# A change to a kernel

A Trainium2 kernel in Tile. Each change is traced through the code before it is run; then its result is given, and at the end why.

## The inputs

The reference program's inputs, by name, type and shape:

~~~text
x: float32 [32, 64, 256]
cond_1024: float32 [32, 256]
L0_cond_W: float32 [256, 512]
L0_cond_b: float32 [256]
L0_cond_alpha: float32 [256]
L0_ffn_W_A: float32 [8, 64, 256]
L0_ffn_W_B: float32 [8, 512, 64]
L0_ffn_W_up: float32 [8, 512, 256]
L0_ffn_W_down: float32 [8, 256, 512]
L1_cond_Wx: float32 [256, 256]
L1_cond_Wh: float32 [256, 256]
L1_cond_b: float32 [256]
L1_ffn_w1: float32 [1024, 256]
L1_ffn_w2: float32 [256, 1024]
~~~

## The kernel

This version passes the check below.

~~~python
from contextlib import ExitStack
import concourse.bass as bass
import concourse.tile as tile
from concourse import mybir
from concourse._compat import with_exitstack
from concourse.masks import make_identity
F32 = mybir.dt.float32
BF = mybir.dt.bfloat16
AF = mybir.ActivationFunctionType
ALU = mybir.AluOpType
AX = mybir.AxisListType
PSUM = bass.MemoryType.PSUM
P = 128
B, T, D = 32, 64, 256
KC = D // P
TB = 256
NB = B * T // TB
NS = TB // B
TT = TB // P
E, R, F = 8, 64, 512
FC = F // P
NER = E * R // P
HID = 1024
HC = HID // P
EPS = 1e-5
MAGIC = 1.5 * 2.0**23
BIG = 3.0e38
@with_exitstack
def two_layer_kernel(
    ctx: ExitStack,
    tc: tile.TileContext,
    x_tok: bass.AP,
    x_t: bass.AP,
    cond_t: bass.AP,
    w_c: bass.AP,
    b_c: bass.AP,
    alpha: bass.AP,
    w_a: bass.AP,
    w_b: bass.AP,
    w_up: bass.AP,
    w_dn: bass.AP,
    w_x: bass.AP,
    w_h: bass.AP,
    b_h: bass.AP,
    w1: bass.AP,
    w2: bass.AP,
    out: bass.AP,
):
    nc = tc.nc
    const = ctx.enter_context(tc.tile_pool(name="const", bufs=1))
    blk = ctx.enter_context(tc.tile_pool(name="blk", bufs=3))
    work = ctx.enter_context(tc.tile_pool(name="work", bufs=3))
    small = ctx.enter_context(tc.tile_pool(name="small", bufs=4))
    ps_s = ctx.enter_context(tc.tile_pool(name="ps_s", bufs=1, space=PSUM))
    ps_gu = ctx.enter_context(tc.tile_pool(name="ps_gu", bufs=2, space=PSUM))
    ps_y = ctx.enter_context(tc.tile_pool(name="ps_y", bufs=2, space=PSUM))
    ps_m = ctx.enter_context(tc.tile_pool(name="ps_m", bufs=2, space=PSUM))
    def load(ap, tag, eng=None):
        t = const.tile(list(ap.shape), F32, tag=tag, name=tag)
        (eng or nc.sync).dma_start(out=t, in_=ap)
        return t
    xT, xtok = {}, {}
    def load_xT(k):
        xT[k] = blk.tile([P, KC, TB], F32, tag="xT", name=f"xT{k}")
        nc.sync.dma_start(out=xT[k], in_=x_t[:, k])
    def load_xtok(k):
        xtok[k] = blk.tile([P, TT, D], F32, tag="xtok", name=f"xtok{k}")
        nc.sync.dma_start(out=xtok[k], in_=x_tok[:, k])
    wc = load(w_c, "wc")
    load_xT(0)
    condT = load(cond_t, "condT", nc.gpsimd)
    bc = load(b_c, "bc", nc.gpsimd)
    al = load(alpha, "al", nc.gpsimd)
    wa = load(w_a, "wa")
    load_xT(1)
    wb = load(w_b, "wb")
    load_xtok(0)
    wup = const.tile([P, E, KC, F], F32, tag="wup", name="wup")
    wdn = const.tile([P, E, FC, D], F32, tag="wdn", name="wdn")
    for e in range(E):
        nc.sync.dma_start(out=wup[:, e], in_=w_up[:, e])
        nc.sync.dma_start(out=wdn[:, e], in_=w_dn[:, e])
    wx = load(w_x, "wx", nc.gpsimd)
    wh = load(w_h, "wh", nc.gpsimd)
    bh = load(b_h, "bh", nc.gpsimd)
    w1f = load(w1, "w1f", nc.gpsimd)
    w2f = load(w2, "w2f", nc.gpsimd)
    ident = const.tile([P, P], F32, tag="ident", name="ident")
    make_identity(nc, ident)
    ident_b = const.tile([P, P], BF, tag="identb", name="ident_b")
    nc.vector.tensor_copy(ident_b, ident)
    ones = const.tile([P, TB], F32, tag="ones", name="ones")
    nc.gpsimd.memset(ones, 1.0)
    half = const.tile([P, TT, 2], F32, tag="half", name="half")
    nc.gpsimd.memset(half, 0.5)
    ind = const.tile([P, NER, E], F32, tag="ind", name="ind")
    nc.gpsimd.memset(ind, 0.0)
    for c in range(NER):
        nc.gpsimd.memset(ind[0:R, c, 2 * c : 2 * c + 1], 1.0)
        nc.gpsimd.memset(ind[R:P, c, 2 * c + 1 : 2 * c + 2], 1.0)
    eid = const.tile([P, TT, E], F32, tag="eid", name="eid")
    for e in range(E):
        nc.gpsimd.memset(eid[:, :, e : e + 1], float(e - E))
    leak1 = const.tile([P, KC], F32, tag="leak1", name="leak1")
    nc.vector.tensor_scalar(leak1, al, -1.0, 1.0, ALU.mult, ALU.add)
    leak = const.tile([P, KC, B], F32, tag="leak", name="leak")
    nc.vector.tensor_copy(leak, leak1.unsqueeze(2).to_broadcast([P, KC, B]))
    hs, hs2 = {}, {}
    def prefill(pst, w, w0, bias, src):
        for c in range(KC):
            cols = slice(c * P, (c + 1) * P)
            nc.tensor.matmul(
                pst[:, c, :], bias[0:1, cols], ones[0:1, :],
                start=(c == 0), stop=False, skip_group_check=True,
            )
            for kc in range(KC):
                nc.tensor.matmul(
                    pst[:, c, :], w[:, w0 + kc, cols], src[:, kc, :],
                    start=False, stop=(kc == KC - 1), skip_group_check=True,
                )
    def recur(pst, w, hp, t):
        s = slice(t * B, (t + 1) * B)
        for c in range(KC):
            for kc in range(KC):
                nc.tensor.matmul(
                    pst[:, c, s], w[:, kc, c * P : (c + 1) * P], hp[:, kc, :],
                    start=False, stop=(kc == KC - 1), skip_group_check=True,
                )
    def scan1(k):
        pst = ps_s.tile([P, KC, TB], F32, tag="s1", name=f"s1_{k}")
        prefill(pst, wc, KC, bc, xT[k])
        hs[k] = blk.tile([P, KC, TB], F32, tag="hs", name=f"hs{k}")
        for t in range(NS):
            s = slice(t * B, (t + 1) * B)
            if t:
                hp = hs[k][:, :, (t - 1) * B : t * B]
            else:
                hp = hs[k - 1][:, :, TB - B : TB] if k else condT
            v = small.tile([P, KC, B], F32, tag="v", name="v")
            nc.gpsimd.tensor_tensor(v, hp, leak, ALU.mult)
            recur(pst, wc, hp, t)
            g = small.tile([P, KC, B], F32, tag="g", name="g")
            nc.scalar.activation(g, pst[:, :, s], AF.Sigmoid)
            gz = small.tile([P, KC, B], F32, tag="gz", name="gz")
            nc.vector.tensor_tensor(gz, g, xT[k][:, :, s], ALU.mult)
            pre = small.tile([P, KC, B], F32, tag="pre", name="pre")
            nc.vector.tensor_tensor(pre, gz, v, ALU.add)
            nc.scalar.activation(hs[k][:, :, s], pre, AF.Tanh)
            yield
    ghT, wts = {}, {}
    def route(k):
        ghT[k] = blk.tile([P, NER, TB], F32, tag="ghT", name=f"ghT{k}", bufs=2)
        sq = blk.tile([P, NER, TB], F32, tag="sq", name=f"sq{k}", bufs=1)
        for h in range(NER // 2):
            pg = ps_m.tile([P, 2, TB], F32, tag="m", name="pg")
            for j in range(2):
                c = 2 * h + j
                for kc in range(KC):
                    nc.tensor.matmul(
                        pg[:, j, :], wa[:, kc, c * P : (c + 1) * P], hs[k][:, kc, :],
                        start=(kc == 0), stop=(kc == KC - 1),
                    )
            two = slice(2 * h, 2 * h + 2)
            nc.vector.tensor_copy(ghT[k][:, two, :], pg)
            nc.scalar.activation(sq[:, two, :], ghT[k][:, two, :], AF.Square)
            yield
        pss = ps_m.tile([P, TT, E], F32, tag="m", name="pss")
        for tt in range(TT):
            for c in range(NER):
                nc.tensor.matmul(
                    pss[:, tt, :], sq[:, c, tt * P : (tt + 1) * P], ind[:, c, :],
                    start=(c == 0), stop=(c == NER - 1),
                )
        sc = small.tile([P, TT, E], F32, tag="sc", name="sc")
        nc.vector.tensor_copy(sc, pss)
        yield
        top = small.tile([P, TT, 2], F32, tag="top", name="top")
        sels = []
        for i in range(2):
            mx = top[:, :, i : i + 1]
            nc.vector.tensor_reduce(mx, sc, AX.X, ALU.max)
            eq = small.tile([P, TT, E], F32, tag="eq", name="eq")
            nc.vector.tensor_tensor(eq, sc, mx.to_broadcast([P, TT, E]), ALU.is_equal)
            cand = small.tile([P, TT, E], F32, tag="cand", name="cand")
            nc.vector.tensor_tensor(cand, eq, eid, ALU.mult)
            first = small.tile([P, TT, 1], F32, tag="first", name="first")
            nc.vector.tensor_reduce(first, cand, AX.X, ALU.min)
            sel = small.tile([P, TT, E], F32, tag=f"sel{i}", name="sel")
            nc.vector.tensor_tensor(sel, eid, first.to_broadcast([P, TT, E]), ALU.is_equal)
            sels.append(sel)
            if i == 0:
                rest = small.tile([P, TT, E], F32, tag="rest", name="rest")
                nc.vector.scalar_tensor_tensor(rest, sel, -BIG, sc, ALU.mult, ALU.add)
                sc = rest
        root = small.tile([P, TT, 2], F32, tag="root", name="root")
        nc.gpsimd.tensor_tensor(root, top, half, ALU.pow)
        dif = small.tile([P, TT, 2], F32, tag="dif", name="dif")
        nc.vector.tensor_tensor(dif[:, :, 0:1], root[:, :, 0:1], root[:, :, 1:2], ALU.subtract)
        nc.vector.tensor_tensor(dif[:, :, 1:2], root[:, :, 1:2], root[:, :, 0:1], ALU.subtract)
        pr = small.tile([P, TT, 2], F32, tag="pr", name="pr")
        nc.scalar.activation(pr, dif, AF.Sigmoid)
        ws = []
        for i in range(2):
            w = small.tile([P, TT, E], F32, tag=f"w{i}", name="w")
            nc.vector.tensor_tensor(
                w, sels[i], pr[:, :, i : i + 1].to_broadcast([P, TT, E]), ALU.mult
            )
            ws.append(w)
        wts[k] = blk.tile([P, TT, E], F32, tag="wts", name=f"wts{k}")
        nc.vector.tensor_tensor(wts[k], ws[0], ws[1], ALU.add)
        yield
    acc = {}
    def experts(k):
        acc[k] = blk.tile([P, TT, D], F32, tag="acc", name=f"acc{k}")
        py = [None] * E
        def up(u):
            e, f = divmod(u, FC)
            cols = slice(f * P, (f + 1) * P)
            rows = slice((e % 2) * R, (e % 2 + 1) * R)
            gu = ps_gu.tile([P, 2, TB], F32, tag="gu", name="gu")
            for kc in range(KC):
                nc.tensor.matmul(
                    gu[:, 1, :], wup[:, e, kc, cols], hs[k][:, kc, :],
                    start=(kc == 0), stop=(kc == KC - 1),
                )
            nc.tensor.matmul(
                gu[:, 0, :], wb[rows, e // 2, cols], ghT[k][rows, e // 2, :],
                start=True, stop=True,
            )
            sg = work.tile([P, TB], F32, tag="sg", name="sg")
            nc.scalar.activation(sg, gu[:, 0, :], AF.Sigmoid)
            sl = work.tile([P, TB], F32, tag="sl", name="sl")
            nc.vector.tensor_tensor(sl, sg, gu[:, 0, :], ALU.mult)
            a = work.tile([P, TB], F32, tag="a", name="a")
            nc.vector.tensor_tensor(a, sl, gu[:, 1, :], ALU.mult)
            return a
        def down(u, a):
            e, f = divmod(u, FC)
            if f == 0:
                py[e] = ps_y.tile([P, TT, D], F32, tag="y", name="y")
            for tt in range(TT):
                nc.tensor.matmul(
                    py[e][:, tt, :], a[:, tt * P : (tt + 1) * P], wdn[:, e, f, :],
                    start=(f == 0 and tt == 0), stop=(f == FC - 1), skip_group_check=True,
                )
            if f == FC - 1:
                for tt in range(TT):
                    nc.vector.scalar_tensor_tensor(
                        acc[k][:, tt, :], py[e][:, tt, :], wts[k][:, tt, e : e + 1],
                        acc[k][:, tt, :] if e else xtok[k][:, tt, :],
                        ALU.mult, ALU.add,
                    )
        a = up(0)
        for u in range(E * FC):
            nxt = up(u + 1) if u + 1 < E * FC else None
            down(u, a)
            a = nxt
            yield
    def scan2(k):
        xn = work.tile([P, KC, TB], F32, tag="xn", name="xn", bufs=2)
        pt = ps_m.tile([P, KC, TB], F32, tag="m", name="pt")
        for c in range(KC):
            for tt in range(TT):
                nc.tensor.transpose(
                    pt[:, c, tt * P : (tt + 1) * P], acc[k][:, tt, c * P : (c + 1) * P], ident
                )
        nc.vector.tensor_copy(xn, pt)
        pst = ps_s.tile([P, KC, TB], F32, tag="s2", name=f"s2_{k}")
        prefill(pst, wx, 0, bh, xn)
        hs2[k] = blk.tile([P, KC, TB], F32, tag="hs2", name=f"hs2_{k}")
        yield
        for t in range(NS):
            s = slice(t * B, (t + 1) * B)
            if t:
                hp = hs2[k][:, :, (t - 1) * B : t * B]
            else:
                hp = hs2[k - 1][:, :, TB - B : TB] if k else condT
            recur(pst, wh, hp, t)
            nc.scalar.activation(hs2[k][:, :, s], pst[:, :, s], AF.Tanh)
            yield
    wq, ws_ = {}, {}
    def quant_w(name, src):
        n1, n2 = src.shape[1], src.shape[2]
        part = small.tile([P, 1], F32, tag="part", name="part")
        nc.vector.tensor_reduce(part, src, AX.XY, ALU.add, apply_absolute_value=True)
        pm = ps_m.tile([P, 1], F32, tag="m", name="pm")
        nc.tensor.matmul(pm, ones[:, 0:P], part, start=True, stop=True)
        s = const.tile([P, 1], F32, tag=f"s_{name}", name=f"s_{name}")
        nc.vector.tensor_scalar(s, pm, 1.0 / (P * n1 * n2), EPS, ALU.mult, ALU.max)
        inv = small.tile([P, 1], F32, tag="inv", name="inv")
        nc.vector.reciprocal(inv, s)
        q = const.tile([P, n1, n2], BF, tag=f"q_{name}", name=f"q_{name}")
        nc.vector.tensor_scalar(src, src, inv, 1.0, ALU.mult, ALU.min)
        nc.vector.tensor_scalar(src, src, -1.0, MAGIC, ALU.max, ALU.add)
        nc.vector.tensor_scalar(q, src, -MAGIC, None, ALU.add)
        wq[name], ws_[name] = q, s
    def quant_x(src, n, s_w, tag):
        am = small.tile([P, 1], F32, tag=f"am{tag}", name="am")
        nc.vector.tensor_reduce(am, src, AX.X, ALU.max, apply_absolute_value=True)
        nc.vector.tensor_scalar(am, am, EPS, None, ALU.max)
        sc = small.tile([P, 1], F32, tag=f"qs{tag}", name="qs")
        nc.vector.reciprocal(sc, am)
        nc.vector.tensor_scalar(sc, sc, 127.0, None, ALU.mult)
        dq = small.tile([P, 1], F32, tag=f"dq{tag}", name="dq")
        nc.vector.tensor_scalar(dq, am, 1.0 / 127.0, s_w, ALU.mult, ALU.mult)
        r = work.tile([P, n], F32, tag=f"r{tag}", name="r", bufs=2)
        nc.vector.tensor_scalar(r, src, sc, MAGIC, ALU.mult, ALU.add)
        q = work.tile([P, n], BF, tag=f"q{tag}", name="q", bufs=2)
        nc.vector.tensor_scalar(q, r, -MAGIC, 127.0, ALU.add, ALU.min)
        return q, dq
    def turn(q, n, tag):
        pt = ps_m.tile([P, n, P], BF, tag="m", name="ptb")
        for c in range(n):
            nc.tensor.transpose(pt[:, c, :], q[:, c * P : (c + 1) * P], ident_b)
        qT = work.tile([P, n, P], BF, tag=f"qT{tag}", name="qT", bufs=2)
        nc.vector.tensor_scalar(qT, pt, -128.0, None, ALU.max)
        return qT
    def ffn2(k):
        q1T, dq1, h1 = [], [], []
        for tt in range(TT):
            pt = ps_m.tile([P, D], F32, tag="m", name="ph")
            for c in range(KC):
                nc.tensor.transpose(
                    pt[:, c * P : (c + 1) * P], hs2[k][:, c, tt * P : (tt + 1) * P], ident
                )
            q, dq = quant_x(pt, D, ws_["w1"], "a")
            dq1.append(dq)
            yield
            q1T.append(turn(q, KC, "a"))
            yield
        for tt in range(TT):
            h = work.tile([P, HID], F32, tag="h1", name="h1", bufs=2)
            for o in range(HID // 512):
                cols = slice(o * 512, (o + 1) * 512)
                pm = ps_m.tile([P, 512], F32, tag="m", name="pm1")
                for kc in range(KC):
                    nc.tensor.matmul(
                        pm, q1T[tt][:, kc, :], wq["w1"][:, kc, cols],
                        start=(kc == 0), stop=(kc == KC - 1),
                    )
                nc.scalar.activation(h[:, cols], pm, AF.Gelu, scale=dq1[tt])
            h1.append(h)
        yield
        for tt in range(TT):
            q, dq2 = quant_x(h1[tt], HID, ws_["w2"], "b")
            yield
            q2T = turn(q, HC, "b")
            yield
            po = ps_m.tile([P, D], F32, tag="m", name="po")
            for c in range(HC):
                nc.tensor.matmul(
                    po, q2T[:, c, :], wq["w2"][:, c, :],
                    start=(c == 0), stop=(c == HC - 1),
                )
            o = work.tile([P, D], F32, tag="o", name="o")
            nc.vector.scalar_tensor_tensor(o, po, dq2, acc[k][:, tt, :], ALU.mult, ALU.add)
            r0 = k * TB + tt * P
            nc.sync.dma_start(out=out[r0 : r0 + P, :], in_=o)
            yield
    def run(*gens):
        for g in gens:
            for _ in g:
                pass
    def chain(*gens):
        for g in gens:
            yield from g
    run(scan1(0), route(0))
    quant_w("w1", w1f)
    quant_w("w2", w2f)
    for k in range(NB):
        if k + 2 < NB:
            load_xT(k + 2)
        if k + 1 < NB:
            load_xtok(k + 1)
        ahead = chain(scan1(k + 1), route(k + 1)) if k + 1 < NB else iter(())
        behind = chain(scan2(k - 1), ffn2(k - 1)) if k else iter(())
        for u, _ in enumerate(experts(k)):
            if u % 2 == 0:
                next(ahead, None)
            else:
                next(behind, None)
            if u >= 20:
                next(behind, None)
        run(ahead, behind)
    run(scan2(NB - 1), ffn2(NB - 1))
def _layouts(i):
    def split(a, n):
        return a.reshape(n, P, *a.shape[1:]).swapaxes(0, 1)
    xs = i["x"].transpose(1, 0, 2).reshape(B * T, D)
    return {
        "x_tok": xs.reshape(NB, TT, P, D).transpose(2, 0, 1, 3),
        "x_t": xs.reshape(NB, TB, KC, P).transpose(3, 0, 2, 1),
        "cond_t": split(i["cond_1024"].T, KC),
        "w_c": split(i["L0_cond_W"].T, 2 * KC),
        "b_c": i["L0_cond_b"].reshape(1, D),
        "alpha": i["L0_cond_alpha"].reshape(KC, P).T,
        "w_a": split(i["L0_ffn_W_A"].reshape(E * R, D).T, KC),
        "w_b": i["L0_ffn_W_B"].reshape(E // 2, 2, F, R).transpose(1, 3, 0, 2).reshape(P, E // 2, F),
        "w_up": i["L0_ffn_W_up"].reshape(E, F, KC, P).transpose(3, 0, 2, 1),
        "w_dn": i["L0_ffn_W_down"].reshape(E, D, FC, P).transpose(3, 0, 2, 1),
        "w_x": split(i["L1_cond_Wx"], KC),
        "w_h": split(i["L1_cond_Wh"], KC),
        "b_h": i["L1_cond_b"].reshape(1, D),
        "w1": split(i["L1_ffn_w1"].T, KC),
        "w2": split(i["L1_ffn_w2"].T, HC),
    }
def kernel(**inputs):
    import numpy as _np
    import concourse.bacc as _bacc
    import concourse.tile as _tile
    from concourse.bass_utils import run_bass_kernel_spmd as _run
    nc = _bacc.Bacc("TRN2", target_bir_lowering=False, num_devices=1)
    arrays, args = {}, []
    for name, a in _layouts({k: _np.asarray(v) for k, v in inputs.items()}).items():
        a = _np.ascontiguousarray(a)
        arrays[f"in_{name}_dram"] = a
        args.append(nc.dram_tensor(f"in_{name}_dram", a.shape, F32, kind="ExternalInput").ap())
    args.append(nc.dram_tensor("out_dram", (B * T, D), F32, kind="ExternalOutput").ap())
    with _tile.TileContext(nc) as tc:
        two_layer_kernel(tc, *args)
    r = _run(nc, [arrays], core_ids=[0])
    got = r.results[0]["out_dram"]
    return _np.ascontiguousarray(got.reshape(T, B, D).transpose(1, 0, 2))
~~~

## The check

Each version is built for the chip and then run in the instruction-level simulator with its race detector on. The run must end, and the outputs must be finite and agree with the reference within bounds. A version can fail by a data race, a semaphore race, a deadlock, NaN or inf, wrong values, a read of memory that it has not written, or a refusal by the build. The simulator fills memory that was never written with NaN and refuses most reads of bytes that still belong to an earlier tile. Tile gives a tile its slot at its first write; tiles of one tag take their slots in the order in which the code first writes them, while other ready work may be reordered; a deadlock over slots is found when the kernel is built. The race detector takes semaphore waits and drains, with what follows from them, as order. Queue order serves between TensorE's matmuls and transposes, except in the row-tile case below; on another engine it does not order a compute instruction's write after an earlier compute instruction's read, whatever the distance. It also counts as data races, when nothing orders them, two engines on one PSUM bank and 32-partition quadrant, reads included; two matmuls from different row tiles of one tiling mode into one bank and quadrant; and two Pool instructions in which different Q7 cores both read or both write the same 16 partitions, the cores being counted from each operand's start partition. A wait on an engine's compute instruction covers its earlier compute instructions. Most reads of SBUF or PSUM bytes last written under another tensor's name are refused, padding included.

## Change 1, to the kernel above

~~~diff
--- before.py
+++ after.py
@@ -6,10 +6,14 @@
 from concourse.masks import make_identity
 F32 = mybir.dt.float32
 BF = mybir.dt.bfloat16
+I32 = mybir.dt.int32
+U32 = mybir.dt.uint32
 AF = mybir.ActivationFunctionType
 ALU = mybir.AluOpType
 AX = mybir.AxisListType
 PSUM = bass.MemoryType.PSUM
+DRAM = bass.MemoryType.DRAM
+SP = mybir.EngineType.SP
 P = 128
 B, T, D = 32, 64, 256
 KC = D // P
@@ -19,12 +23,15 @@
 TT = TB // P
 E, R, F = 8, 64, 512
 FC = F // P
-NER = E * R // P
+REG = B * T
+NT = (2 * B * T - E) // P + E
+ROWS = (E + 1) * REG
+WBC = F // 2
+WAC = KC * P
 HID = 1024
 HC = HID // P
 EPS = 1e-5
 MAGIC = 1.5 * 2.0**23
-BIG = 3.0e38
 @with_exitstack
 def two_layer_kernel(
     ctx: ExitStack,
@@ -48,13 +55,16 @@
 ):
     nc = tc.nc
     const = ctx.enter_context(tc.tile_pool(name="const", bufs=1))
+    keep = ctx.enter_context(tc.tile_pool(name="keep", bufs=1))
     blk = ctx.enter_context(tc.tile_pool(name="blk", bufs=3))
     work = ctx.enter_context(tc.tile_pool(name="work", bufs=3))
     small = ctx.enter_context(tc.tile_pool(name="small", bufs=4))
+    wts_p = ctx.enter_context(tc.tile_pool(name="wts_p", bufs=3))
+    dram = ctx.enter_context(tc.tile_pool(name="dram", bufs=1, space=DRAM))
     ps_s = ctx.enter_context(tc.tile_pool(name="ps_s", bufs=1, space=PSUM))
-    ps_gu = ctx.enter_context(tc.tile_pool(name="ps_gu", bufs=2, space=PSUM))
-    ps_y = ctx.enter_context(tc.tile_pool(name="ps_y", bufs=2, space=PSUM))
-    ps_m = ctx.enter_context(tc.tile_pool(name="ps_m", bufs=2, space=PSUM))
+    ps_g = ctx.enter_context(tc.tile_pool(name="ps_g", bufs=1, space=PSUM))
+    ps_u = ctx.enter_context(tc.tile_pool(name="ps_u", bufs=1, space=PSUM))
+    ps_m = ctx.enter_context(tc.tile_pool(name="ps_m", bufs=4, space=PSUM))
     def load(ap, tag, eng=None):
         t = const.tile(list(ap.shape), F32, tag=tag, name=tag)
         (eng or nc.sync).dma_start(out=t, in_=ap)
@@ -63,48 +73,63 @@
     def load_xT(k):
         xT[k] = blk.tile([P, KC, TB], F32, tag="xT", name=f"xT{k}")
         nc.sync.dma_start(out=xT[k], in_=x_t[:, k])
-    def load_xtok(k):
-        xtok[k] = blk.tile([P, TT, D], F32, tag="xtok", name=f"xtok{k}")
-        nc.sync.dma_start(out=xtok[k], in_=x_tok[:, k])
     wc = load(w_c, "wc")
     load_xT(0)
     condT = load(cond_t, "condT", nc.gpsimd)
     bc = load(b_c, "bc", nc.gpsimd)
     al = load(alpha, "al", nc.gpsimd)
+    load_xT(1)
     wa = load(w_a, "wa")
-    load_xT(1)
-    wb = load(w_b, "wb")
-    load_xtok(0)
-    wup = const.tile([P, E, KC, F], F32, tag="wup", name="wup")
-    wdn = const.tile([P, E, FC, D], F32, tag="wdn", name="wdn")
-    for e in range(E):
-        nc.sync.dma_start(out=wup[:, e], in_=w_up[:, e])
-        nc.sync.dma_start(out=wdn[:, e], in_=w_dn[:, e])
-    wx = load(w_x, "wx", nc.gpsimd)
-    wh = load(w_h, "wh", nc.gpsimd)
-    bh = load(b_h, "bh", nc.gpsimd)
-    w1f = load(w1, "w1f", nc.gpsimd)
-    w2f = load(w2, "w2f", nc.gpsimd)
+    wx = load(w_x, "wx")
+    wh = load(w_h, "wh")
+    bh = load(b_h, "bh")
+    w1f = load(w1, "w1f")
+    w2f = load(w2, "w2f")
     ident = const.tile([P, P], F32, tag="ident", name="ident")
     make_identity(nc, ident)
     ident_b = const.tile([P, P], BF, tag="identb", name="ident_b")
     nc.vector.tensor_copy(ident_b, ident)
     ones = const.tile([P, TB], F32, tag="ones", name="ones")
     nc.gpsimd.memset(ones, 1.0)
-    half = const.tile([P, TT, 2], F32, tag="half", name="half")
+    ones_b = const.tile([P, P], BF, tag="onesb", name="ones_b")
+    nc.gpsimd.memset(ones_b, 1.0)
+    before_f = const.tile([P, P], F32, tag="before_f", name="before_f")
+    nc.gpsimd.affine_select(
+        out=before_f, in_=ones[:, 0:P], pattern=[[1, P]], compare_op=ALU.is_gt,
+        fill=0.0, base=0, channel_multiplier=-1,
+    )
+    before = const.tile([P, P], BF, tag="before", name="before")
+    nc.vector.tensor_copy(before, before_f)
+    half = const.tile([P, 2], F32, tag="half", name="half")
     nc.gpsimd.memset(half, 0.5)
-    ind = const.tile([P, NER, E], F32, tag="ind", name="ind")
-    nc.gpsimd.memset(ind, 0.0)
-    for c in range(NER):
-        nc.gpsimd.memset(ind[0:R, c, 2 * c : 2 * c + 1], 1.0)
-        nc.gpsimd.memset(ind[R:P, c, 2 * c + 1 : 2 * c + 2], 1.0)
-    eid = const.tile([P, TT, E], F32, tag="eid", name="eid")
+    eid = const.tile([P, E], F32, tag="eid", name="eid")
+    ebase = const.tile([P, E], F32, tag="ebase", name="ebase")
     for e in range(E):
-        nc.gpsimd.memset(eid[:, :, e : e + 1], float(e - E))
+        nc.gpsimd.memset(eid[:, e : e + 1], float(e))
+        nc.gpsimd.memset(ebase[:, e : e + 1], float(e * REG))
+    tno = const.tile([1, NT], F32, tag="tno", name="tno")
+    for i in range(NT):
+        nc.gpsimd.memset(tno[:, i : i + 1], float(i))
     leak1 = const.tile([P, KC], F32, tag="leak1", name="leak1")
     nc.vector.tensor_scalar(leak1, al, -1.0, 1.0, ALU.mult, ALU.add)
     leak = const.tile([P, KC, B], F32, tag="leak", name="leak")
     nc.vector.tensor_copy(leak, leak1.unsqueeze(2).to_broadcast([P, KC, B]))
+    xg_rows = dram.tile([ROWS, D], F32, tag="xg_rows", name="xg_rows")
+    yg_rows = dram.tile([ROWS, D], F32, tag="yg_rows", name="yg_rows")
+    w_ab = dram.tile([E, P, WBC + WAC], F32, tag="w_ab", name="w_ab")
+    for par in range(2):
+        for h in range(2):
+            nc.scalar.dma_start(
+                out=w_ab[par::2, h * R : (h + 1) * R, 0:WBC].rearrange("q r f -> r q f"),
+                in_=w_b[par * R : (par + 1) * R, :, h * WBC : (h + 1) * WBC],
+            )
+    for kc in range(KC):
+        for h in range(2):
+            c0 = WBC + kc * P + h * R
+            nc.scalar.dma_start(
+                out=w_ab[:, :, c0 : c0 + R].rearrange("e p r -> p e r"),
+                in_=wa[:, kc, :].rearrange("p (e r) -> p e r", e=E),
+            )
     hs, hs2 = {}, {}
     def prefill(pst, w, w0, bias, src):
         for c in range(KC):
@@ -147,114 +172,218 @@
             nc.vector.tensor_tensor(pre, gz, v, ALU.add)
             nc.scalar.activation(hs[k][:, :, s], pre, AF.Tanh)
             yield
-    ghT, wts = {}, {}
+    taken = keep.tile([P, E], BF, tag="taken", name="taken")
+    nc.gpsimd.memset(taken, 0.0)
+    slots, wts = {}, {}
+    scatters = []
     def route(k):
-        ghT[k] = blk.tile([P, NER, TB], F32, tag="ghT", name=f"ghT{k}", bufs=2)
-        sq = blk.tile([P, NER, TB], F32, tag="sq", name=f"sq{k}", bufs=1)
-        for h in range(NER // 2):
-            pg = ps_m.tile([P, 2, TB], F32, tag="m", name="pg")
-            for j in range(2):
-                c = 2 * h + j
-                for kc in range(KC):
-                    nc.tensor.matmul(
-                        pg[:, j, :], wa[:, kc, c * P : (c + 1) * P], hs[k][:, kc, :],
-                        start=(kc == 0), stop=(kc == KC - 1),
-                    )
-            two = slice(2 * h, 2 * h + 2)
-            nc.vector.tensor_copy(ghT[k][:, two, :], pg)
-            nc.scalar.activation(sq[:, two, :], ghT[k][:, two, :], AF.Square)
-            yield
-        pss = ps_m.tile([P, TT, E], F32, tag="m", name="pss")
         for tt in range(TT):
-            for c in range(NER):
-                nc.tensor.matmul(
-                    pss[:, tt, :], sq[:, c, tt * P : (tt + 1) * P], ind[:, c, :],
-                    start=(c == 0), stop=(c == NER - 1),
-                )
-        sc = small.tile([P, TT, E], F32, tag="sc", name="sc")
-        nc.vector.tensor_copy(sc, pss)
-        yield
-        top = small.tile([P, TT, 2], F32, tag="top", name="top")
-        sels = []
-        for i in range(2):
-            mx = top[:, :, i : i + 1]
-            nc.vector.tensor_reduce(mx, sc, AX.X, ALU.max)
-            eq = small.tile([P, TT, E], F32, tag="eq", name="eq")
-            nc.vector.tensor_tensor(eq, sc, mx.to_broadcast([P, TT, E]), ALU.is_equal)
-            cand = small.tile([P, TT, E], F32, tag="cand", name="cand")
-            nc.vector.tensor_tensor(cand, eq, eid, ALU.mult)
-            first = small.tile([P, TT, 1], F32, tag="first", name="first")
-            nc.vector.tensor_reduce(first, cand, AX.X, ALU.min)
-            sel = small.tile([P, TT, E], F32, tag=f"sel{i}", name="sel")
-            nc.vector.tensor_tensor(sel, eid, first.to_broadcast([P, TT, E]), ALU.is_equal)
-            sels.append(sel)
-            if i == 0:
-                rest = small.tile([P, TT, E], F32, tag="rest", name="rest")
-                nc.vector.scalar_tensor_tensor(rest, sel, -BIG, sc, ALU.mult, ALU.add)
-                sc = rest
-        root = small.tile([P, TT, 2], F32, tag="root", name="root")
-        nc.gpsimd.tensor_tensor(root, top, half, ALU.pow)
-        dif = small.tile([P, TT, 2], F32, tag="dif", name="dif")
-        nc.vector.tensor_tensor(dif[:, :, 0:1], root[:, :, 0:1], root[:, :, 1:2], ALU.subtract)
-        nc.vector.tensor_tensor(dif[:, :, 1:2], root[:, :, 1:2], root[:, :, 0:1], ALU.subtract)
-        pr = small.tile([P, TT, 2], F32, tag="pr", name="pr")
-        nc.scalar.activation(pr, dif, AF.Sigmoid)
-        ws = []
-        for i in range(2):
-            w = small.tile([P, TT, E], F32, tag=f"w{i}", name="w")
-            nc.vector.tensor_tensor(
-                w, sels[i], pr[:, :, i : i + 1].to_broadcast([P, TT, E]), ALU.mult
-            )
-            ws.append(w)
-        wts[k] = blk.tile([P, TT, E], F32, tag="wts", name=f"wts{k}")
-        nc.vector.tensor_tensor(wts[k], ws[0], ws[1], ALU.add)
-        yield
-    acc = {}
-    def experts(k):
-        acc[k] = blk.tile([P, TT, D], F32, tag="acc", name=f"acc{k}")
-        py = [None] * E
-        def up(u):
-            e, f = divmod(u, FC)
-            cols = slice(f * P, (f + 1) * P)
-            rows = slice((e % 2) * R, (e % 2 + 1) * R)
-            gu = ps_gu.tile([P, 2, TB], F32, tag="gu", name="gu")
+            n = k * TT + tt
+            cols = slice(tt * P, (tt + 1) * P)
+            pg = ps_m.tile([P, E * R], F32, tag="m", name="pg")
             for kc in range(KC):
                 nc.tensor.matmul(
-                    gu[:, 1, :], wup[:, e, kc, cols], hs[k][:, kc, :],
+                    pg, hs[k][:, kc, cols], wa[:, kc, :],
                     start=(kc == 0), stop=(kc == KC - 1),
                 )
+            sq = work.tile([P, E, R], F32, tag="sq", name="sq", bufs=2)
+            nc.scalar.activation(sq, pg.rearrange("p (e r) -> p e r", e=E), AF.Square)
+            sc = small.tile([P, E], F32, tag="sc", name="sc")
+            nc.vector.tensor_reduce(sc, sq, AX.X, ALU.add)
+            yield
+            pt = ps_m.tile([P, D], F32, tag="m", name="pth")
+            for c in range(KC):
+                nc.tensor.transpose(pt[:, c * P : (c + 1) * P], hs[k][:, c, cols], ident)
+            htok = work.tile([P, D], F32, tag="htok", name="htok")
+            nc.scalar.activation(htok, pt, AF.Copy)
+            top = small.tile([P, E], F32, tag="top", name="top")
+            nc.vector.max(top, sc)
+            best = small.tile([P, E], U32, tag="best", name="best")
+            nc.vector.max_index(best, top, sc)
+            bestf = small.tile([P, 2], F32, tag="bestf", name="bestf")
+            nc.vector.tensor_copy(bestf, best[:, 0:2])
+            sel = small.tile([P, 2, E], F32, tag="sel", name="sel")
+            for i in range(2):
+                nc.vector.tensor_scalar(sel[:, i, :], eid, bestf[:, i : i + 1], None, ALU.is_equal)
+            both = small.tile([P, E], BF, tag="both", name="both")
+            nc.vector.tensor_tensor(both, sel[:, 0, :], sel[:, 1, :], ALU.add)
+            pr = ps_m.tile([P, E], F32, tag="m", name="prk")
+            nc.tensor.matmul(pr, before, both, start=True, stop=False)
+            nc.tensor.matmul(pr, ones_b, taken, start=False, stop=True)
+            nc.vector.tensor_tensor(taken, taken, both, ALU.add)
+            yield
+            row = small.tile([P, E], F32, tag="row", name="row")
+            nc.vector.tensor_tensor(row, pr, ebase, ALU.add)
+            mine = small.tile([P, 2, E], F32, tag="mine", name="mine")
+            for i in range(2):
+                nc.vector.tensor_tensor(mine[:, i, :], sel[:, i, :], row, ALU.mult)
+            slot = small.tile([P, 2], F32, tag="slot", name="slot")
+            nc.vector.tensor_reduce(slot, mine, AX.X, ALU.add)
+            slots[n] = keep.tile([P, 2], I32, tag=f"slots{n}", name=f"slots{n}")
+            nc.vector.tensor_copy(slots[n], slot)
+            for i in range(2):
+                s = nc.gpsimd.indirect_dma_start(
+                    out=xg_rows[:, :],
+                    out_offset=bass.IndirectOffsetOnAxis(ap=slots[n][:, i : i + 1], axis=0),
+                    in_=htok[:, :], in_offset=None,
+                    bounds_check=E * REG - 1, oob_is_err=True,
+                )
+                for other in scatters:
+                    tc.declare_no_dep(s.ins, other.ins, reason="rows of their own")
+                scatters.append(s)
+            root = small.tile([P, 2], F32, tag="root", name="root")
+            nc.gpsimd.tensor_tensor(root, top[:, 0:2], half, ALU.pow)
+            dif = small.tile([P, 2], F32, tag="dif", name="dif")
+            nc.vector.tensor_tensor(dif[:, 0:1], root[:, 0:1], root[:, 1:2], ALU.subtract)
+            nc.vector.tensor_tensor(dif[:, 1:2], root[:, 1:2], root[:, 0:1], ALU.subtract)
+            wts[n] = keep.tile([P, 2], F32, tag=f"wts{n}", name=f"wts{n}")
+            nc.scalar.activation(wts[n], dif, AF.Sigmoid)
+            yield
+    table = keep.tile([1, 2, NT], I32, tag="table", name="table")
+    def make_table():
+        pc = ps_m.tile([P, E], F32, tag="m", name="pc")
+        nc.tensor.matmul(pc, ones_b, taken, start=True, stop=True)
+        te = small.tile([1, E], F32, tag="te", name="te")
+        nc.vector.tensor_scalar(te, pc[0:1, :], 1.0 / P, 0.5 - 0.5 / P, ALU.mult, ALU.add)
+        nc.vector.tensor_scalar(te, te, MAGIC, -MAGIC, ALU.add, ALU.add)
+        cum = small.tile([1, E], F32, tag="cum", name="cum")
+        nc.vector.tensor_tensor_scan(cum, te, te, 0.0, ALU.bypass, ALU.add)
+        step = small.tile([1, E], F32, tag="step", name="step")
+        nc.vector.tensor_scalar(step, te, -float(P), float(REG), ALU.mult, ALU.add)
+        past = small.tile([1, NT, E], F32, tag="past", name="past")
+        nc.vector.tensor_tensor(
+            past, cum.unsqueeze(1).to_broadcast([1, NT, E]),
+            tno.unsqueeze(2).to_broadcast([1, NT, E]), ALU.is_le,
+        )
+        tab = small.tile([1, 2, NT], F32, tag="tab", name="tab")
+        nc.vector.tensor_reduce(tab[:, 0, :], past, AX.X, ALU.add)
+        nc.vector.tensor_tensor(past, past, step.unsqueeze(1).to_broadcast([1, NT, E]), ALU.mult)
+        nc.vector.tensor_reduce(tab[:, 1, :], past, AX.X, ALU.add)
+        nc.vector.scalar_tensor_tensor(
+            tab[:, 1, :], tno, float(P), tab[:, 1, :], ALU.mult, ALU.add
+        )
+        nc.vector.tensor_scalar(tab[:, 0, :], tab[:, 0, :], float(E - 1), None, ALU.min)
+        nc.vector.tensor_copy(table, tab)
+    row_of, wab, wue, wde, xg, xgT, ghT, aT, ys = {}, {}, {}, {}, {}, {}, {}, {}, {}
+    stores = []
+    def t_load(i):
+        e_i = nc.values_load(
+            table[0:1, 0, i : i + 1], [SP], min_val=0, max_val=E - 1,
+            skip_runtime_bounds_check_because="held to E - 1 when the table is made",
+        )
+        row_of[i] = nc.values_load(
+            table[0:1, 1, i : i + 1], [SP], min_val=0, max_val=ROWS - P,
+            skip_runtime_bounds_check_because="tiles start in a region or in the spare one",
+        )
+        xg[i] = work.tile([P, D], F32, tag="xg", name=f"xg{i}")
+        nc.sync.dma_start(out=xg[i], in_=xg_rows[bass.ds(row_of[i], P), :])
+        wab[i] = wts_p.tile([P, WBC + WAC], F32, tag="wab", name=f"wab{i}")
+        nc.sync.dma_start(out=wab[i], in_=w_ab[bass.ds(e_i, 1)].rearrange("o p c -> (o p) c"))
+        wue[i] = wts_p.tile([P, KC, F], F32, tag="wue", name=f"wue{i}")
+        nc.sync.dma_start(out=wue[i], in_=w_up[:, bass.ds(e_i, 1)].rearrange("p o k f -> p (o k) f"))
+        wde[i] = wts_p.tile([P, FC, D], F32, tag="wde", name=f"wde{i}")
+        nc.sync.dma_start(out=wde[i], in_=w_dn[:, bass.ds(e_i, 1)].rearrange("p o c d -> p (o c) d"))
+    def t_turn(i):
+        pt = ps_m.tile([P, KC, P], F32, tag="m", name="ptx")
+        for c in range(KC):
+            nc.tensor.transpose(pt[:, c, :], xg[i][:, c * P : (c + 1) * P], ident)
+        xgT[i] = work.tile([P, KC, P], F32, tag="xgT", name=f"xgT{i}")
+        nc.vector.tensor_copy(xgT[i], pt)
+    def t_gh(i):
+        pt = ps_m.tile([P, P], F32, tag="m", name="pgh")
+        for kc in range(KC):
             nc.tensor.matmul(
-                gu[:, 0, :], wb[rows, e // 2, cols], ghT[k][rows, e // 2, :],
-                start=True, stop=True,
+                pt, wab[i][:, WBC + kc * P : WBC + (kc + 1) * P], xgT[i][:, kc, :],
+                start=(kc == 0), stop=(kc == KC - 1),
             )
-            sg = work.tile([P, TB], F32, tag="sg", name="sg")
-            nc.scalar.activation(sg, gu[:, 0, :], AF.Sigmoid)
-            sl = work.tile([P, TB], F32, tag="sl", name="sl")
-            nc.vector.tensor_tensor(sl, sg, gu[:, 0, :], ALU.mult)
-            a = work.tile([P, TB], F32, tag="a", name="a")
-            nc.vector.tensor_tensor(a, sl, gu[:, 1, :], ALU.mult)
-            return a
-        def down(u, a):
-            e, f = divmod(u, FC)
-            if f == 0:
-                py[e] = ps_y.tile([P, TT, D], F32, tag="y", name="y")
-            for tt in range(TT):
+        ghT[i] = work.tile([P, P], F32, tag="ghT", name=f"ghT{i}")
+        nc.vector.tensor_copy(ghT[i], pt)
+    sls = {}
+    def t_g(i):
+        g = ps_g.tile([P, 2, F], F32, tag="g", name="g")
+        for j in range(FC // 2):
+            for h in range(2):
+                rows = slice(h * R, (h + 1) * R)
                 nc.tensor.matmul(
-                    py[e][:, tt, :], a[:, tt * P : (tt + 1) * P], wdn[:, e, f, :],
-                    start=(f == 0 and tt == 0), stop=(f == FC - 1), skip_group_check=True,
-                )
-            if f == FC - 1:
-                for tt in range(TT):
-                    nc.vector.scalar_tensor_tensor(
-                        acc[k][:, tt, :], py[e][:, tt, :], wts[k][:, tt, e : e + 1],
-                        acc[k][:, tt, :] if e else xtok[k][:, tt, :],
-                        ALU.mult, ALU.add,
-                    )
-        a = up(0)
-        for u in range(E * FC):
-            nxt = up(u + 1) if u + 1 < E * FC else None
-            down(u, a)
-            a = nxt
+                    g[:, h, j * P : (j + 1) * P],
+                    wab[i][rows, j * P : (j + 1) * P], ghT[i][rows, :],
+                    start=True, stop=True,
+                )
+        gv = g[:, :, 0 : 2 * P]
+        sg = work.tile([P, 2, 2 * P], F32, tag="sg", name="sg")
+        nc.scalar.activation(sg, gv, AF.Sigmoid)
+        sls[i] = work.tile([P, 2, 2 * P], F32, tag="sl", name="sl")
+        nc.vector.tensor_tensor(sls[i], sg, gv, ALU.mult)
+    def t_up(i):
+        u = ps_u.tile([P, FC, P], F32, tag="u", name="u")
+        for f in range(FC):
+            for kc in range(KC):
+                nc.tensor.matmul(
+                    u[:, f, :], wue[i][:, kc, f * P : (f + 1) * P], xgT[i][:, kc, :],
+                    start=(kc == 0), stop=(kc == KC - 1),
+                )
+            if f == 1:
+                yield
+        aT[i] = work.tile([P, FC, P], F32, tag="a", name=f"a{i}")
+        nc.vector.tensor_tensor(
+            aT[i], sls[i].rearrange("p h (j c) -> p (h j) c", c=P), u, ALU.mult
+        )
+    def t_down(i):
+        y = ps_m.tile([P, D], F32, tag="m", name="y")
+        for f in range(FC):
+            nc.tensor.matmul(
+                y, aT[i][:, f, :], wde[i][:, f, :],
+                start=(f == 0), stop=(f == FC - 1),
+            )
+            if f == 1:
+                yield
+        ys[i] = work.tile([P, D], F32, tag="ys", name=f"ys{i}")
+        nc.scalar.activation(ys[i], y, AF.Copy)
+        s = nc.sync.dma_start(out=yg_rows[bass.ds(row_of[i], P), :], in_=ys[i])
+        for other in stores:
+            tc.declare_no_dep(s.ins, other.ins, reason="rows of their own")
+        stores.append(s)
+    def tiles(ns):
+        ns = list(ns)
+        for j in range(-2, len(ns) + 1):
+            at = lambda d: ns[j + d] if 0 <= j + d < len(ns) else None
+            if j == -2:
+                t_load(ns[0])
+                if len(ns) > 1:
+                    t_load(ns[1])
+            if at(0) is not None:
+                t_g(at(0))
+                yield
+                yield from t_up(at(0))
+                yield
+            if at(1) is not None:
+                t_gh(at(1))
+            if at(2) is not None:
+                if j + 2 > 1:
+                    t_load(at(2))
+                t_turn(at(2))
+            yield
+            if at(-1) is not None:
+                yield from t_down(at(-1))
+                yield
+    acc = {}
+    def combine(k):
+        acc[k] = blk.tile([P, TT, D], F32, tag="acc", name=f"acc{k}")
+        xk = blk.tile([P, TT, D], F32, tag="xtok", name=f"xtok{k}")
+        nc.sync.dma_start(out=xk, in_=x_tok[:, k])
+        for tt in range(TT):
+            n = k * TT + tt
+            for i in range(2):
+                yi = work.tile([P, D], F32, tag=f"y{i}", name="yi")
+                nc.gpsimd.indirect_dma_start(
+                    out=yi[:, :], out_offset=None, in_=yg_rows[:, :],
+                    in_offset=bass.IndirectOffsetOnAxis(ap=slots[n][:, i : i + 1], axis=0),
+                    bounds_check=E * REG - 1, oob_is_err=True,
+                )
+                nc.vector.scalar_tensor_tensor(
+                    acc[k][:, tt, :], yi, wts[n][:, i : i + 1],
+                    acc[k][:, tt, :] if i else xk[:, tt, :], ALU.mult, ALU.add,
+                )
             yield
     def scan2(k):
         xn = work.tile([P, KC, TB], F32, tag="xn", name="xn", bufs=2)
@@ -264,10 +393,10 @@
                 nc.tensor.transpose(
                     pt[:, c, tt * P : (tt + 1) * P], acc[k][:, tt, c * P : (c + 1) * P], ident
                 )
-        nc.vector.tensor_copy(xn, pt)
-        pst = ps_s.tile([P, KC, TB], F32, tag="s2", name=f"s2_{k}")
+        nc.scalar.activation(xn, pt, AF.Copy)
+        pst = ps_s.tile([P, KC, TB], F32, tag="s1", name=f"s2_{k}")
         prefill(pst, wx, 0, bh, xn)
-        hs2[k] = blk.tile([P, KC, TB], F32, tag="hs2", name=f"hs2_{k}")
+        hs2[k] = blk.tile([P, KC, TB], F32, tag="hs", name=f"hs2_{k}")
         yield
         for t in range(NS):
             s = slice(t * B, (t + 1) * B)
@@ -361,28 +490,30 @@
         for g in gens:
             for _ in g:
                 pass
-    def chain(*gens):
-        for g in gens:
-            yield from g
-    run(scan1(0), route(0))
-    quant_w("w1", w1f)
-    quant_w("w2", w2f)
+    def weave(a, b):
+        for _ in a:
+            next(b, None)
+        run(b)
+    behind = iter(())
     for k in range(NB):
         if k + 2 < NB:
             load_xT(k + 2)
+        weave(scan1(k), behind)
+        behind = route(k)
+    run(behind)
+    make_table()
+    quant_w("w1", w1f)
+    quant_w("w2", w2f)
+    run(tiles(range(NT)))
+    run(combine(0))
+    for k in range(NB + 1):
+        ahead = iter(())
+        if k < NB:
+            ahead = scan2(k)
         if k + 1 < NB:
-            load_xtok(k + 1)
-        ahead = chain(scan1(k + 1), route(k + 1)) if k + 1 < NB else iter(())
-        behind = chain(scan2(k - 1), ffn2(k - 1)) if k else iter(())
-        for u, _ in enumerate(experts(k)):
-            if u % 2 == 0:
-                next(ahead, None)
-            else:
-                next(behind, None)
-            if u >= 20:
-                next(behind, None)
-        run(ahead, behind)
-    run(scan2(NB - 1), ffn2(NB - 1))
+            run(combine(k + 1))
+        behind = ffn2(k - 1) if k else iter(())
+        weave(ahead, behind)
 def _layouts(i):
     def split(a, n):
         return a.reshape(n, P, *a.shape[1:]).swapaxes(0, 1)
~~~

### Trace

1. Hunks, in order.
- Constants: NT = (4096-8)//128+8 = 39, ROWS = 9*2048 = 18432, REG = 2048, WBC = WAC = 256. NER and BIG are dropped.
- Pools: keep, wts_p (3) and a DRAM pool are added. PSUM becomes ps_s 1, ps_g 1, ps_u 1, ps_m 4.
- Loads: resident wup, wdn and wb go, and wx to w2f move to the sync queue.
- Constants in SBUF: ones_b, before, ebase and tno are added; half and eid change shape, and ind goes.
- DRAM tiles: xg_rows, yg_rows and w_ab. Eight DMAs write w_ab.
- route: ranks the tokens and scatters rows into xg_rows.
- make_table, the t_* stages and tiles: 39 tiles of 128 rows, with registers on SP.
- combine gathers from yg_rows. scan2 now uses tags s1 and hs. The driver is rewritten into phases.

2. PSUM space. s1 is 2*256*4 = 2048 B, one bank. g is 2*512*4 = 4096 B, two banks. u is 4*128*4 = 2048 B, one bank. Tag m has four slots, its largest tiles 2048 B (pg, and ptb at 8*128*2). The total is 1+2+1+4 = 8, which fits exactly. SBUF loses 64 KiB of wup and wdn and gains 30 KiB in wts_p, so no sum is needed.

3. Row tiles in t_g. Do K=64 matmuls from rows 0-63 and 64-127 meet in one bank? The output `g[:, h, j * P : (j + 1) * P]` puts h=0 in the first bank and h=1 in the second, as each h plane is 2048 B. The page on PSUM in the Trainium skill forbids different row tiles in one bank and quadrant; these have a bank each.

4. Layout of w_ab. `w_ab[par::2, h * R : (h + 1) * R, 0:WBC]` is [4,64,256], turned to [64,4,256], against w_b's [64,4,256]. The wa part duplicates 64 columns for h=0 and h=1, so pgh holds gh in partitions 0-63 and again in 64-127. The f chunk is 2h+j, matching `"p h (j c) -> p (h j) c"` and u[:, f]. The weights line up.

5. Ranks. affine_select keeps 1 where j-p > 0, so `before` sums earlier tokens only. `taken` is read by the second matmul before the add of `both`, and Tile orders that write after the read. It holds at most 16 per partition, exact in bf16. A slot is rank + 2048*e, at most 16383, and equal to no other slot. So each scatter has rows of its own, as the declared lack of dependency says.

6. Table. te rounds count/128 + 0.496: count 0 gives 0, 1 gives 0.504 and so 1, 128 gives 1.496 and so 1. This is a ceiling. The scan is `tensor_tensor_scan(cum, te, te, 0.0, ALU.bypass, ALU.add)`; it is a running sum if bypass passes the state. The printed lines do not show which operand passes, so nothing rests on it. With a running sum, tile i starts at e*2048 + 128*(i - cum of earlier experts), and a surplus tile at 16384 + 128*(i - total). The total is at most 39 and at least 32, so up to 7 surplus tiles fall in the spare region, inside ROWS. Store rows are disjoint too.

7. Slots in tiles(). At step j, t_load(j+2) asks for the fourth wde while wde[j-1] is still to be read by t_down(j-1), later in the code. Does this close a cycle? t_down(j-1) needs aT[j-1], a ps_m slot and a ys slot. The ys slot is freed by a store earlier than that load. None of them needs wde[j+2], so the load waits and then proceeds. xg, wab, wue and xgT have had their last readers of j-1 by then. No deadlock follows.

8. Phase tags. hs and hs2 share three slots: at k, scan2 writes hs2[k] and reads hs2[k-1], while ffn2 reads hs2[k-1]. acc holds k-1, k and k+1, three slots. s1 is used by one scan at a time. This holds for k=0, a middle k and the last.

9. Pool. The memsets and the pow all start at partition 0, so each core keeps to its own 16 partitions. The old memset at R:P is gone. max and max_index work on 8 values with a U32 index, and the copy to F32 precedes use. No illegal operand is visible here.

10. Who writes xg_rows before it is read? The only writers are the scatters in route, 32 of them with 128 rows each: 4096 of 18432 rows. The reader is `nc.sync.dma_start(out=xg[i], in_=xg_rows[bass.ds(row_of[i], P), :])`, always 128 rows. Take an expert with 520 tokens: its five tiles read rows 0-639 of its region, and rows 520-639 have no writer. If the real tiles number 36, tiles 36-38 read 384 rows of the spare region, none of which anything writes. No memset or DMA fills xg_rows in the printed code. Only counts that are all multiples of 128 would leave experts without padding, and then the total is 32 and seven spare tiles are read. So unwritten rows are read for every input.

11. Where does that data go? The check fills unwritten memory with NaN. t_turn transposes xg[i] on TensorE against ident. The TensorE page of the Trainium skill gives a transpose as `in.T @ identity` in a transpose mode. If it multiplies, 0*NaN spreads to every token of the tile and to the output. If it only moves data, the NaN stays in padding columns of xgT, passes through pgh, g, Sigmoid, u and y, and is stored in padding rows of yg_rows.

12. Does the second case close it? combine gathers `slots[n]` rows only, so padding rows would not reach the output. NaN would still turn up on the way, in the DMA, the matmuls and the activations. Nothing printed masks it.

13. Order around the scatters and stores. Pairs of scatters are excused from each other, so a reader must be ordered after each of them. Whether the builder keeps all the writers is not in the printed lines. It is a possible race only.

14. Weighing. The surest fault is the read of unwritten rows of xg_rows, on every schedule. It meets the check as NaN in xg, then in the transposes. The same event could be reported as a read of unwritten memory. The race in step 13 and the bypass in step 6 are only possible. The way to a pass is that the simulator lets NaN stay in the padding rows. The forecast is NaN on the way.

Verdict before the run: it produces NaN or inf (chance of passing: 27 in 100).

### Result

The version produced NaN or inf.

~~~text
NonfiniteError: xg_rows_190 has 21504 nan elements, 65.625%
~~~

## Trying a fix

Step 10 found this: `xg_rows_190` is read at padding rows that no scatter writes. 21504 nan elements at 65.625% make a read of 32768, or 128 rows of 256, with 84 rows unwritten. A repair can write every row before the scatters, the spare region included.

~~~diff
--- before.py
+++ after.py
@@ -117,4 +117,10 @@
     xg_rows = dram.tile([ROWS, D], F32, tag="xg_rows", name="xg_rows")
     yg_rows = dram.tile([ROWS, D], F32, tag="yg_rows", name="yg_rows")
+    zrow = const.tile([P, D], F32, tag="zrow", name="zrow")
+    nc.gpsimd.memset(zrow, 0.0)
+    nc.scalar.dma_start(
+        out=xg_rows[:, :].rearrange("(n p) d -> p n d", p=P),
+        in_=zrow.unsqueeze(1).to_broadcast([P, ROWS // P, D]),
+    )
     w_ab = dram.tile([E, P, WBC + WAC], F32, tag="w_ab", name="w_ab")
     for par in range(2):
~~~

All 18432 rows hold zeros before the scatters, so padding stays finite through Sigmoid and the matmuls. The fill adds 1 KiB per partition and about 1152 row writes per DMA engine. The main risk is order: scatters excused from one another may lose their edge to the fill, though one fill and the shared Pool queue make that less likely. The scan's bypass and the whole-tensor gather from yg_rows remain untested. A pass is somewhat likelier than not. Chance of passing: 66 in 100.

The patched version produced NaN or inf.

~~~text
NonfiniteError: yg_rows_191 has 25344 nan elements, 77.34375% of the runs that the gather moves
~~~

### A second try, on top of the first

The first fault is gone: `xg_rows` no longer fails, and one that it hid shows. 25344 nan elements at 77.34375% make 32768 moved, 128 rows of 256, of which 99 have no output in `yg_rows_191`. Step 6 left the scan open. Likely `ALU.bypass` passes the first operand, `te`, not the running state, so `cum` becomes te + te instead of a sum over experts. Tile i then starts at 128*i plus the steps of experts with 2*te <= i. With one expert past, rows begin at 2048 + 128*te at the earliest, beyond the first rows of region 1, whose slots token tile 0 gathers. The fault is in the scan line that change 1 added. A repair has to supply a true running sum; multiplying the state by one does so in either operand order, at the source of every tile start.

~~~diff
--- before.py
+++ after.py
@@ -254,5 +254,5 @@
         nc.vector.tensor_scalar(te, te, MAGIC, -MAGIC, ALU.add, ALU.add)
         cum = small.tile([1, E], F32, tag="cum", name="cum")
-        nc.vector.tensor_tensor_scan(cum, te, te, 0.0, ALU.bypass, ALU.add)
+        nc.vector.tensor_tensor_scan(cum, ones[0:1, 0:E], te, 0.0, ALU.mult, ALU.add)
         step = small.tile([1, E], F32, tag="step", name="step")
         nc.vector.tensor_scalar(step, te, -float(P), float(REG), ALU.mult, ALU.add)
~~~

Multiplication by one and then addition of `te` gives cumulative tile counts whichever operand the state is. The 39 tiles then cover each expert's occupied rows, so every gathered slot has been stored. No space is added, and both inputs start at partition 0. The remaining risk is that the declared lack of dependency between stores leaves a gather short of a wait, or that missing stores rather than the table caused the message. A pass looks likelier than not. Chance of passing: 80 in 100.

The patched version passed the check.

The pass confirms both patches together: the fill makes padding rows finite, and the multiply gives a running sum, so the rows gathered have been stored. It confirms the likely reading of `ALU.bypass` only indirectly. The faults are cured, not hidden; the version was not run on a chip. The fill adds a wait: `route`'s first scatter waits for zeros in all 18432 rows, even those that no early rank can reach.

## Why change 1 failed

The check text gives the rule for both faults: memory that was never written is NaN, and a version fails by reading it. The messages show that a DMA that moves it is such a read. First, a buffer filled by scatters but loaded as `xg_rows[bass.ds(row_of[i], P), :]` needs a writer for every row of the tile. The kernel before change 1 had no row buffers: the experts read `hs[k]` directly, for every token.

The second fault has its own rule: the table that places the tiles must cover every slot that `combine` gathers. That needs tile i offset by the tiles of all earlier experts, so `cum` must carry its state from one expert to the next. With `ALU.bypass` it did not, which the cured run bears out.

On a chip (not run) the padding rows hold leftover HBM bytes, and `combine` gathers only slot rows. Only a leftover NaN or inf matters there, if the transpose multiplies by `ident`, so harm from the first fault is unclear. The second would put leftover bytes of `yg_rows` into the output.

The trace in hindsight. Step 10 decided the first failure. Step 14 is off in one detail: it places the NaN in xg, then in the transposes, but the message names the source of the load, so the NaN is caught before any transpose. That also settles its hope that "the simulator lets NaN stay in the padding rows": it does not. Whether a transpose spreads NaN (step 11) stays open.

Step 6 saw the doubt about `ALU.bypass` but went on with "nothing rests on it". The tile starts rest on it, and so do step 10's five tiles for 520 tokens. Step 14 called it only possible; it was the second fault. Step 13's race did not show: the patched version keeps both uses of `declare_no_dep` and passes. The counts of 8 PSUM banks, 30 KiB and 39 tiles recount as written.

To carry over. When rows are scattered into a DRAM buffer and later read in whole fixed tiles, compare the rows written with the rows each tile reads, padding and spare tiles included, and look for the line that fills the rest. Then check that the computed tile starts cover every slot gathered later: an operator whose passing operand is in doubt, such as a bypass in a scan, carries that whole claim.
